# A change to a kernel

A Trainium2 kernel in raw Bass. Each change is traced through the code before it is run; then its result is given, and at the end why.

## The inputs

From the reference program:

~~~python
kernel_name = 'mk_xattn_ffn_d1_seqx_r4_c6ec25'
~~~

The reference program's inputs, by name, type and shape:

~~~text
x: float32 [16, 128, 256]
ctx_1024: float32 [16, 128, 256]
L0_xattn_wqg: float32 [256]
L0_xattn_bqg: float32 [256]
L0_xattn_wkg: float32 [256]
L0_xattn_bkg: float32 [256]
L0_xattn_wvg: float32 [256]
L0_xattn_bvg: float32 [256]
L0_xattn_wql: float32 [256]
L0_xattn_bql: float32 [256]
L0_xattn_wkl: float32 [256]
L0_xattn_bkl: float32 [256]
L0_xattn_wvl: float32 [256]
L0_xattn_bvl: float32 [256]
L0_xattn_wp: float32 [256]
L0_xattn_bp: float32 [256]
L0_ffn_gate_w: float32 [256, 8]
L0_ffn_w1: float32 [8, 256, 1024]
L0_ffn_b1: float32 [8, 1024]
L0_ffn_w2: float32 [8, 1024, 256]
L0_ffn_b2: float32 [8, 256]
~~~

## The kernel

This version passes the check below. Parts that the changes do not touch are left out, as marked.

~~~python
from contextlib import ExitStack
import concourse.bass as bass
from concourse import mybir
ALU = mybir.AluOpType
ACT = mybir.ActivationFunctionType
AX = mybir.AxisListType
F32 = mybir.dt.float32
I32 = mybir.dt.int32
BF16 = mybir.dt.bfloat16
F16 = mybir.dt.float16
P = 128
EPS = 1e-5
BIG = 3.0e38
PARAMS = 20
def after(eng, sem, value):
    if value > 0:
        eng.wait_ge(sem, value)
def xattn_moe_kernel(nc, x, ctx_in, ctx_t, q_rows, ck, vcol, bias9, gate, w1, b1x, w2, out):
    T, _, D = x.shape
    E = w1.shape[0]
    C = D // P
    F = w1.shape[2] // C
    FC = F // P
    NH = 4
    HD = D // NH
    TOKENS = T * P
    NB = 2 * TOKENS // P + E - 1
    ROWS = TOKENS + P
    SCALE = float(D) ** -0.5
    XSCALE = 256.0
    WSCALE = 2.0 ** 14
    NV = 4
    xn_dram = nc.dram_tensor("xn_rows", (ROWS, D + E), F32, kind="Internal").ap()
    with ExitStack() as ctx:
        def sb(name, shape, dt=F32):
            return ctx.enter_context(nc.sbuf_tensor(name, shape, dt))
        def sem(name):
            return ctx.enter_context(nc.semaphore(name))
        PIECE = 1024
        HALF = 2 * PIECE
        SLOT = 4 * PIECE
        SPARE = E
        W = sb("W", [P, E + 1, SLOT])
# ... lines 44 to 47 left out
        wsq = sb("wsq", [P, 3 * E])
# ... lines 49 to 55 left out
        EXPP = sb("EXPP", [P, E, PARAMS])
        slot_par = sb("slot_par", [P, E + 1, PARAMS])
        XP = sb("XP", [P, 3, PARAMS])
        XR = sb("XR", [P, 2 * HALF])
        X = XR[:, 0:T * D].rearrange("p (t d) -> p t d", t=T)
        XS = XR[:, :].rearrange("p (n x) -> p n x", n=2)
        XW = [XS[:, n, :].bitcast(F16).rearrange("p (c r f) -> p c r f", c=C, r=2) for n in range(2)]
        def carver(whole):
            used = [0]
            def piece(*shape):
                n = 1
                for s in shape:
                    n *= s
                a = whole[:, used[0]:used[0] + n]
                used[0] += n
                names = "abcd"[:len(shape)]
                return a.rearrange(f"p ({' '.join(names)}) -> p {' '.join(names)}", **dict(zip(names, shape)))
            return piece
# ... lines 74 to 77 left out
        CX = early(NV, D)
# ... lines 79 to 81 left out
        GROUP = 8
# ... lines 83 to 85 left out
        KW = att(2, D)
        KB = att(2, D)
# ... lines 88 to 92 left out
        vT = att(NV, NH, P)
# ... lines 94 to 109 left out
        XG = rout(3, D + E)
        XT = rout(2 * C * P)[:, :].bitcast(F16).rearrange("p (n r c t) -> p n r c t", n=2, r=2, c=C)
# ... lines 112 to 114 left out
        Y = rout(2, D)
        iotaBX = shared[:, 6400:6400 + NB * T].bitcast(F16).rearrange("p (b t) -> p b t", b=NB)
# ... lines 117 to 119 left out
        V = late(NB * T)[:, :].bitcast(F16).rearrange("p (b t) -> p b t", b=NB)
# ... lines 121 to 123 left out
        ones32 = sb("ones32", [P, P])
# ... lines 125 to 128 left out
        GW = sb("GW", [P, C, E])
        vcols = sb("vcols", [P, 2 * NH + C])
        half = sb("half", [P, 1])
# ... lines 132 to 137 left out
        rs2 = sb("rs2", [P, 2, 2])
# ... lines 139 to 172 left out
        ps = [ctx.enter_context(nc.psum_tensor(f"bank{n}", [P, 512], F32)) for n in range(8)]
        pS = [ps[n][:, 0:4 * HD].rearrange("p (c g e) -> p c g e", c=C, g=2) for n in range(2)]
        ex = [ps[n][:, 4 * HD:8 * HD].rearrange("p (a e) -> p a e", e=HD) for n in range(2)]
        QW = ps[2][:, :].rearrange("p (g d) -> p g d", g=2)
        QB = ps[3][:, :].rearrange("p (g d) -> p g d", g=2)
        pAT = ps[4][:, 0:D].rearrange("p (c d) -> p c d", c=C)
        pO = ps[5][:, 0:D]
        pL = ps[6][:, 0:T * E].rearrange("p (t e) -> p t e", e=E)
        pXT = ps[6][:, 2 * P:2 * P + D].rearrange("p (c n) -> p c n", c=C)
        pBack = ps[5][:, 0:T * E]
        pCount = ps[5][:, T * E:2 * T * E]
        pGram = ps[7][:, :].rearrange("p (e f) -> p e f", f=P)
        pGram2 = [ps[n][:, 0:P] for n in range(3)]
        pSum = ps[7][:, 0:3 * E]
        pTok = ps[4][:, 0:NB]
        pHT = [[ps[2 * n + m][:, :].rearrange("p (c n) -> p c n", n=P) for m in range(2)] for n in range(2)]
        pY = [ps[4][:, 0:D], ps[5][:, 0:D]]
        pGT = ps[6][:, 0:D].rearrange("p (c n) -> p c n", c=C)
        x_in = [sem(f"x_in{n}") for n in range(5)]
        c_in = [sem(f"c_in{n}") for n in range(NV)]
        vt_in = [sem(f"vt_in{n}") for n in range(NV)]
        rows_in, v_in, g_in, b1_in, bias_in = (sem("rows_in"), sem("v_in"), sem("g_in"), sem("b1_in"), sem("bias_in"))
        w_in = [sem(f"w_in{n}") for n in range(4)]
# ... lines 196 to 200 left out
        x1_out = sem("x1_out")
        filled, made, eye_step = sem("filled"), sem("made"), sem("eye_step")
        spread, wp_ok = sem("spread"), sem("wp_ok")
        kw_in, kb_in = sem("kw_in"), sem("kb_in")
        b1sq_ok, gram_ok, trace_ok = sem("b1sq_ok"), sem("gram_ok"), sem("trace_ok")
        gram2_ok, trace2_ok = sem("gram2_ok"), sem("trace2_ok")
        wsum_mm, scale_step, scale1_ok = sem("wsum_mm"), sem("scale_step"), sem("scale1_ok")
        wsum2_mm, scale2_step, scale2_ok = sem("wsum2_mm"), sem("scale2_step"), sem("scale2_ok")
        st1a, st1, rs1a, rs1_ok = sem("st1a"), sem("st1"), sem("rs1a"), sem("rs1_ok")
        st2a, st2, rs2a, rs2b, rs2_ok = sem("st2a"), sem("st2"), sem("rs2a"), sem("rs2b"), sem("rs2_ok")
        var_last, inv_last = sem("var_last"), sem("inv_last")
        qmul, q_ok, kmul, k_ok = sem("qmul"), sem("q_ok"), sem("kmul"), sem("k_ok")
        s_ok, max_ok, exp_ok, inv_ok, pr_ok = sem("s_ok"), sem("max_ok"), sem("exp_ok"), sem("inv_ok"), sem("pr_ok")
        vt_ok, at_ok, as_ok, o_ok, x1_ok = sem("vt_ok"), sem("at_ok"), sem("as_ok"), sem("o_ok"), sem("x1_ok")
        xn_ok, xt_ok, xts_ok, l_ok = sem("xn_ok"), sem("xt_ok"), sem("xts_ok"), sem("l_ok")
        route = sem("route")
        gap_ok, gate_exp, mask_ok, rank_ok = sem("gap_ok"), sem("gate_exp"), sem("mask_ok"), sem("rank_ok")
# ... lines 218 to 227 left out
        waited_sp, waited_act = sem("waited_sp"), sem("waited_act")
        FIRST, LAST = -2, T + 4
        CONVERTED = 4 * E
        MADE = 10
        FETCH = (0, 1, 2, 4, 5, 6, 8, 9, 10, 12, 13, 14, 15, 16, 17, 18)
        PRODUCT = (3, 4, 5, 7, 8, 9, 11, 12)
        SUMS1 = 14
        def rs1_calls(t):
            return 1 if t == 0 else 2 + t // 4
        def piece(slot, n, part=None):
            at = n * PIECE
            if part is None:
                return W[:, slot, at:at + PIECE]
            return Wh[:, slot, 2 * at + part * PIECE:2 * at + (part + 1) * PIECE]
        def whole(a):
            return a.rearrange("p a x -> p (a x)")
        def params_of(b):
            return slot_par[:, SPARE, :] if b < 4 else XP[:, b % 3, :]
        def par_uses(b):
            return (b - 4) // 3 + 1
        block = ctx.enter_context(nc.Block())
        @block.sync
        def _(sp):
            def load_x(a, b, n):
                sp.dma_start(X[:, a:b, :], x[a:b].rearrange("t p d -> p t d")).then_inc(x_in[n], 16)
            def load_ctx(t):
                sp.dma_start(CX[:, t % NV, :], ctx_in[t]).then_inc(c_in[t % NV], 16)
            def load_vt(t):
                sp.dma_start(vT[:, t % NV].rearrange("p h n -> p (h n)"), ctx_t[t]).then_inc(vt_in[t % NV], 16)
            load_x(0, 1, 0)
            load_ctx(0)
# ... lines 259 to 323 left out
        def _(pool):
            pool.dma_start(vcols[:, :], vcol).then_inc(v_in, 16)
            pool.dma_start(GW[:, :, :].rearrange("p c e -> p (c e)"), gate).then_inc(g_in, 16)
            pool.dma_start(EXPP[:, :, :], b1x).then_inc(b1_in, 16)
            pool.wait_ge(filled, 11)
            pool.affine_select(out=ident[:, :], in_=ident[:, :], compare_op=ALU.not_equal, fill=1.0, base=0,
                               pattern=[[-1, P]], channel_multiplier=1).then_inc(made, 1)
            pool.affine_select(out=notri[:, :], in_=notri[:, :], compare_op=ALU.is_ge, fill=-1.0, base=-1,
                               pattern=[[1, P]], channel_multiplier=-1).then_inc(made, 1)
            pool.iota(iotaE[:, :], pattern=[[1, E]], base=-E, channel_multiplier=0,
                      allow_small_or_imprecise_dtypes=True).then_inc(made, 1)
            pool.iota(iota8[:, :], pattern=[[1, E]], base=0, channel_multiplier=0,
                      allow_small_or_imprecise_dtypes=True).then_inc(made, 1)
            pool.iota(slotno[:, :], pattern=[[0, 1]], base=0, channel_multiplier=1,
                      allow_small_or_imprecise_dtypes=True).then_inc(made, 1)
            pool.iota(tokid[:, :, :], pattern=[[0, 2], [P, T]], base=-TOKENS, channel_multiplier=1,
                      allow_small_or_imprecise_dtypes=True).then_inc(made, 1)
            def attention(i):
                t = i - 2
                if 0 <= t < T - 2:
                    n = t % 2
                    var, mean, inv, nmr = mv2[:, n, 1:2], mv2[:, n, 0:1], rs2[:, n, 0:1], rs2[:, n, 1:2]
                    pool.wait_ge(st2, t + 1)
                    after(pool, xn_ok, t - 1)
                    pool.tensor_tensor(inv, var, eps[:, :], ALU.add).then_inc(rs2a, 1)
                    pool.wait_ge(rs2a, t + 1)
                    pool.tensor_tensor(inv, inv, half[:, :], ALU.pow).then_inc(rs2b, 1)
                    pool.wait_ge(rs2b, t + 1)
                    pool.tensor_scalar(nmr, mean, inv, -1.0, ALU.mult, ALU.mult).then_inc(rs2_ok, 1)
                t = i + 2
                for t in (0, 1) if i == FIRST else (t,) if 1 < t < T else ():
                    pool.wait_ge(c_in[t % NV], 16 * (t // NV + 1))
                    if t == 0:
                        factors(0, 1)
                        pool.wait_ge(kw_in, 16)
                    after(pool, s_ok, t - 1)
                    c = CX[:, t % NV, :].rearrange("p (o d) -> p o d", o=1).broadcast_to([P, 2, D])
                    pool.tensor_tensor(k[:, t % 2], c, KW, ALU.mult).then_inc(kmul, 1)
                    if t == 0:
                        pool.wait_ge(kb_in, 16)
                    pool.wait_ge(kmul, t + 1)
                    pool.tensor_tensor(k[:, t % 2], k[:, t % 2], KB, ALU.add).then_inc(k_ok, 1)
                for at, a, b in ((-2, 1, 4), (1, 4, 8), (5, 8, 12), (9, 12, 16)):
                    if i == at:
                        factors(a, b)
            calls = [0]
            def factors(a, b):
                calls[0] += 1
                inv = rs1[:, a:b]
                pool.wait_ge(st1, b)
                pool.tensor_tensor(inv, mv1[:, a:b, 1:2].rearrange("p t o -> p (t o)"),
                                   eps[:, :].broadcast_to([P, b - a]), ALU.add).then_inc(rs1a, 1)
                pool.wait_ge(rs1a, calls[0])
                pool.tensor_tensor(inv, inv, half[:, :].broadcast_to([P, b - a]), ALU.pow).then_inc(rs1_ok, 1)
            for i in range(FIRST, T):
                attention(i)
            pool.iota(iotaB128[:, :], pattern=[[P, NB]], base=0, channel_multiplier=0,
                      allow_small_or_imprecise_dtypes=True).then_inc(made, 1)
            pool.iota(eyeE[:, :, :], pattern=[[1, E], [-1, E]], base=0, channel_multiplier=0,
                      allow_small_or_imprecise_dtypes=True).then_inc(eye_step, 1)
            pool.wait_ge(eye_step, 1)
            pool.tensor_scalar(eyeE[:, :, :], eyeE[:, :, :], 0.0, None, ALU.is_equal).then_inc(made, 1)
            pool.wait_ge(bias_placed, 16 * 3)
            pool.iota(iotaR, pattern=[[1, P], [0, GROUP]], base=0, channel_multiplier=0,
                      allow_small_or_imprecise_dtypes=True).then_inc(made, 1)
            for t in range(T - 2, T):
                pool.wait_ge(var_last, t - T + 3)
                pool.tensor_tensor(rs2[:, t % 2, 0:1], rs2[:, t % 2, 0:1], half[:, :], ALU.pow).then_inc(inv_last, 1)
                if t == T - 2:
                    pool.iota(iotaBX, pattern=[[1, NB], [0, 2 * T]], base=0, channel_multiplier=0,
                              allow_small_or_imprecise_dtypes=True).then_inc(made, 1)
            pool.wait_ge(mask_ok, 1)
            pool.wait_ge(gate_exp, 1)
            pool.tensor_tensor(tmpB, mk[1], ew.rearrange("p (t o) -> p t o", o=1).broadcast_to([P, T, E]), ALU.mult)\
                .then_inc(comb_step, 1)
            pool.wait_ge(comb_step, 1)
            pool.tensor_tensor(tmpB, tmpB, mk[0], ALU.add).then_inc(comb_step, 1)
            pool.wait_ge(comb_step, 2)
            pool.wait_ge(den_ok, 2)
# ... lines 403 to 410 left out
            for i in range(-2, NB + 2):
# ... lines 412 to 419 left out
                if 0 <= b:
                    after(pool, added, 16 * b)
                    pool.wait_ge(ys_ok, b + 1)
                    pool.indirect_dma_start(out=out,
                                            out_offset=bass.IndirectOffsetOnAxis(ap=row_of[:, b:b + 1], axis=0),
                                            in_=Y[:, b % 2, :], in_offset=None, compute_op=ALU.add,
                                            bounds_check=ROWS - 1, oob_is_err=True).then_inc(added, 16)
        @block.scalar
        def _(act):
# ... lines 429 to 431 left out
            act.wait_ge(v_in, 16)
            act.activation(vcols[:, 2 * NH:], vcols[:, 2 * NH:], ACT.Copy, scale=2.0).then_inc(wp_ok, 1)
            def normalised(t):
                if 0 <= t < T - 2:
                    act.wait_ge(rs2_ok, t + 1)
                    after(act, xn_out[t % NV], 16 * (t // NV))
                    after(act, xt_ok, t - NV + 1)
                    act.activation(xn[:, t % NV, :], X[:, t, :], ACT.Identity, bias=rs2[:, t % 2, 1:2],
                                   scale=rs2[:, t % 2, 0:1]).then_inc(xn_ok, 1)
            def transposed(t):
                if 0 <= t < T:
                    act.wait_ge(xt_ok, t + 1)
                    after(act, l_ok, t)
                    act.activation(xnT, pXT, ACT.Copy).then_inc(xts_ok, 1)
            def copied(t):
                if 0 <= t < T:
                    act.wait_ge(at_ok, t + 1)
                    after(act, o_ok, t)
                    act.activation(aT, pAT, ACT.Copy).then_inc(as_ok, 1)
            def exponentials(t):
                if 0 <= t < T:
                    n = t % 2
                    act.wait_ge(max_ok, t + 1)
                    for a in range(4):
                        act.activation(ex[n][:, a, :], pS[n][:, a // 2, a % 2, :], ACT.Exp, bias=nmax[:, n, a:a + 1],
                                       accum_out=rsum[:, n, a:a + 1]).then_inc(exp_ok, 1)
            def values(t):
                if 0 <= t < T:
                    act.wait_ge(vt_in[t % NV], 16 * (t // NV + 1))
                    for h in range(NH):
                        act.activation(vT[:, t % NV, h, :], vT[:, t % NV, h, :], ACT.Identity,
                                       bias=vcols[:, NH + h:NH + h + 1], scale=vcols[:, h:h + 1]).then_inc(vt_ok, 1)
            for i in range(FIRST, T - 2):
                copied(i - 1)
                exponentials(i)
                normalised(i - 2)
                transposed(i - 3)
                values(i + 1)
            copied(T - 3)
            exponentials(T - 2)
            exponentials(T - 1)
            normalised(T - 4)
            transposed(T - 5)
            copied(T - 2)
            values(T - 1)
            copied(T - 1)
            transposed(T - 4)
            normalised(T - 3)
            transposed(T - 3)
            transposed(T - 2)
            def square_sums(e):
                act.wait_ge(gram2_ok, e + 1)
                act.activation(pGram2[e % 3], pGram2[e % 3], ACT.Relu, accum_out=wsq[:, 2 * E + e:2 * E + e + 1])\
                   .then_inc(trace2_ok, 1)
            def high(n, src, dst, scales):
                act.activation(whole(piece(dst, n, 0)), whole(piece(src, n)), ACT.Copy,
                               scale=scales).then_inc(high_ok, 1)
            def params(src, dst):
                act.activation(slot_par[:, dst, :], EXPP[:, src, :], ACT.Copy).then_inc(param_ok, 1)
            def biases(src, dst):
                act.activation(B2s[0:3, dst, :], B2[0:3, src, :], ACT.Copy, scale=y_scale[0:3, src]).then_inc(b2_ok, 1)
            square_sums(0)
            transposed(T - 1)
            for e in range(1, 4):
                square_sums(e)
            act.wait_ge(gap_ok, 1)
            act.activation(ew, sel, ACT.Exp).then_inc(gate_exp, 1)
            act.wait_ge(gate_exp, 1)
            act.activation(idle[:, :], sel[:, 0:1], ACT.Gelu).then_inc(gelu_set, 1)
            for e in range(4, E):
                square_sums(e)
            act.wait_ge(comb_ok, 1)
            act.dma_start(xn_dram[0:TOKENS, D:D + E].rearrange("(t p) e -> p t e", p=P), comb).then_inc(comb_out, 16)
            act.wait_ge(scale1_ok, 3)
            act.wait_ge(perm_ok, 1)
            act.wait_ge(bias_placed, 16 * 3)
            act.wait_ge(bias_zero, 3)
            for n in range(NV):
                act.wait_ge(xn_out[n], 16 * (T // NV))
            held = {"src": bass.ds(act.value_load(perm[0:1, 1:2], min_val=0, max_val=E - 1), 1)}
            spare_slot = slice(SPARE, SPARE + 1)
            for n in range(2):
                high(n, held["src"], spare_slot, wscale[:, 0, held["src"]])
            act.wait_ge(scale2_ok, 3)
            act.wait_ge(ohr_ok, 2 * T // GROUP)
            params(held["src"], spare_slot)
            for n in range(2, 4):
                high(n, held["src"], spare_slot, wscale[:, 1, held["src"]])
            for i in range(-1, NB + 1):
                b = i + 1
# ... lines 522 to 559 left out
        def _(dve):
            def col(a):
                return a.rearrange("p (e o) -> p e o", o=1).broadcast_to([P, E, E])
            def stats(t):
                dve.bn_stats(st6[:, 0, t % 2, :], X[:, t, :]).then_inc(st1a, 1)
            def aggregate(t):
                dve.wait_ge(st1a, t + 1)
                dve.bn_aggr(mv1[:, t, :], st6[:, 0, t % 2, :]).then_inc(st1, 1)
            def traces(r):
                dve.wait_ge(gram_ok, 4 * (r + 1))
                dve.tensor_reduce(wsq[:, 4 * r:4 * r + 4], pGram, AX.X, ALU.max).then_inc(trace_ok, 1)
            dve.memset(ones32[:, :], 1.0).then_inc(filled, 1)
            dve.memset(scale_row, SCALE).then_inc(filled, 1)
            dve.memset(half[:, :], -0.5).then_inc(filled, 1)
            dve.memset(eps[:, :], EPS).then_inc(filled, 1)
            dve.memset(pr, 0.0).then_inc(filled, 1)
# ... lines 576 to 596 left out
            def power_of(cols, step, first):
                bits = wpow2[:, cols]
                dve.tensor_scalar(bits, wsum[:, cols].bitcast(I32), 0x7F800000, 1, ALU.bitwise_and, ALU.arith_shift_right)\
                   .then_inc(step, 1)
                dve.wait_ge(step, first + 1)
                dve.tensor_scalar(bits, bits, -1.0, float(0x5F000000), ALU.mult, ALU.add).then_inc(step, 1)
                dve.wait_ge(step, first + 2)
                dve.tensor_scalar(bits, bits, 0x7F800000, None, ALU.bitwise_and).then_inc(step, 1)
                dve.wait_ge(step, first + 3)
                dve.tensor_scalar(winv[:, cols], bits, -1.0, float(0x7F000000), ALU.mult, ALU.add).then_inc(step, 1)
            up, down = wpow2[:, :].bitcast(F32), winv[:, :].bitcast(F32)
            def scales_of_first():
                dve.wait_ge(wsum_mm, 1)
                dve.tensor_scalar(wsum[:, 0:2 * E], pSum[:, 0:2 * E], 1e-30, None, ALU.max).then_inc(scale_step, 1)
                dve.wait_ge(scale_step, 1)
                dve.scalar_tensor_tensor(out=wsum[:, E:2 * E], in0=wsum[:, 0:E], scalar=float(D), in1=wsum[:, E:2 * E],
                                         op0=ALU.mult, op1=ALU.add).then_inc(scale_step, 1)
                dve.wait_ge(scale_step, 2)
                power_of(slice(0, 2 * E), scale_step, 2)
                dve.tensor_scalar(wscale[:, 0, :], up[:, 0:E], WSCALE, None, ALU.mult).then_inc(scale1_ok, 1)
                dve.tensor_scalar(EXPP[:, :, HSC], up[:, E:2 * E], WSCALE, None, ALU.mult).then_inc(scale1_ok, 1)
                dve.wait_ge(scale_step, 6)
                dve.tensor_scalar(EXPP[:, :, HUN], down[:, 0:E], 1.0 / (WSCALE * XSCALE), None, ALU.mult)\
                   .then_inc(scale1_ok, 1)
            def scales_of_second():
                dve.wait_ge(wsum2_mm, 1)
                dve.tensor_scalar(wsum[:, 2 * E:], pSum[:, 2 * E:], 1e-30, None, ALU.max).then_inc(scale2_step, 1)
                dve.wait_ge(scale2_step, 1)
                power_of(slice(2 * E, 3 * E), scale2_step, 1)
                dve.tensor_scalar(wscale[:, 1, :], up[:, 2 * E:], WSCALE, None, ALU.mult).then_inc(scale2_ok, 1)
                dve.scalar_tensor_tensor(out=y_scale[:, :], in0=up[:, 2 * E:], scalar=WSCALE * WSCALE,
                                         in1=up[:, E:2 * E], op0=ALU.mult, op1=ALU.mult).then_inc(scale2_ok, 1)
                dve.wait_ge(scale2_step, 5)
                dve.scalar_tensor_tensor(out=y_unscale[:, :], in0=down[:, 2 * E:], scalar=1.0 / (WSCALE * WSCALE),
                                         in1=down[:, E:2 * E], op0=ALU.mult, op1=ALU.mult).then_inc(scale2_step, 1)
                dve.wait_ge(scale2_step, 6)
                dve.tensor_tensor(EXPP[:, :, PICK:PICK + E], eyeE[:, :, :], col(y_unscale[:, :]), ALU.mult)\
                   .then_inc(scale2_ok, 1)
            def scaled_q(tq):
                dve.wait_ge(spread, 1)
                after(dve, q_ok, tq)
                dve.scalar_tensor_tensor(out=qu, in0=X[:, tq:tq + 1, :].broadcast_to([P, 2, D]),
                                         scalar=mv1[:, tq, 0:1], in1=QW,
                                         op0=ALU.subtract, op1=ALU.mult).then_inc(qmul, 1)
            def affine_q(tq):
                after(dve, s_ok, tq - 1)
                dve.wait_ge(qmul, tq + 1)
                dve.wait_ge(rs1_ok, rs1_calls(tq))
                dve.wait_ge(spread, 2)
                dve.scalar_tensor_tensor(out=q[:, tq % 2], in0=qu, scalar=rs1[:, tq:tq + 1],
                                         in1=QB, op0=ALU.mult, op1=ALU.add).then_inc(q_ok, 1)
            def largest(t):
                n = t % 2
                dve.wait_ge(s_ok, t + 1)
                after(dve, exp_ok, 4 * (t - 1))
                dve.tensor_reduce(nmax[:, n, :], pS[n].rearrange("p c g e -> p (c g) e"), AX.X, ALU.max,
                                  negate=True).then_inc(max_ok, 1)
            scaled_q(0)
            affine_q(0)
# ... lines 656 to 660 left out
            largest(0)
            def normalised(t):
                dve.wait_ge(inv_last, t - T + 3)
                dve.wait_ge(xn_ok, t)
                dve.wait_ge(xn_out[t % NV], 16 * (t // NV))
                dve.wait_ge(xt_ok, t - NV + 1)
                dve.scalar_tensor_tensor(out=xn[:, t % NV, :], in0=X[:, t, :], scalar=mv2[:, t % 2, 0:1],
                                         in1=rs2[:, t % 2, 0:1].broadcast_to([P, D]),
                                         op0=ALU.subtract, op1=ALU.mult).then_inc(xn_ok, 1)
            for i in range(FIRST, T + 1):
# ... lines 671 to 688 left out
                if i == 3:
                    dve.wait_ge(b1_in, 16)
                    dve.tensor_tensor(b1sq[:, :, :], EXPP[:, :, 0:FC], EXPP[:, :, 0:FC], ALU.mult).then_inc(b1sq_ok, 1)
                    dve.wait_ge(b1sq_ok, 1)
                    dve.tensor_reduce(wsq[:, E:2 * E], b1sq[:, :, :], AX.X, ALU.add).then_inc(b1sq_ok, 1)
                if 0 <= t < T:
                    dve.wait_ge(exp_ok, 4 * (t + 1))
# ... lines 696 to 700 left out
                    for c in range(C):
                        dve.scalar_tensor_tensor(out=pr[:, n, 2 * c:2 * c + 2, :], in0=ex[n][:, 2 * c:2 * c + 2, :],
                                                 scalar=vcols[:, 2 * NH + c:2 * NH + c + 1],
                                                 in1=rinv[:, n, 2 * c:2 * c + 2].rearrange("p (a o) -> p a o", o=1)
                                                 .broadcast_to([P, 2, HD]),
                                                 op0=ALU.mult, op1=ALU.mult).then_inc(pr_ok, 1)
                t, n = i - 1, (i - 1) % 2
                if i == T:
                    normalised(T - 2)
                if 0 <= t < T:
                    dve.wait_ge(o_ok, t + 1)
                    dve.tensor_tensor(X[:, t, :], pO, X[:, t, :], ALU.add).then_inc(x1_ok, 1)
                    dve.wait_ge(x1_ok, t + 1)
                    after(dve, st2, t - 1)
                    dve.bn_stats(st6[:, 1, t % 2, :], X[:, t, :]).then_inc(st2a, 1)
                    dve.wait_ge(st2a, t + 1)
                    after(dve, xn_ok, t - 1)
                    after(dve, rs2_ok, min(t - 1, T - 2))
                    dve.bn_aggr(mv2[:, t % 2, :], st6[:, 1, t % 2, :]).then_inc(st2, 1)
                    if t >= T - 2:
                        dve.wait_ge(st2, t + 1)
                        dve.tensor_tensor(rs2[:, n, 0:1], mv2[:, n, 1:2], eps[:, :], ALU.add).then_inc(var_last, 1)
            normalised(T - 1)
            scales_of_first()
            steps = [0]
            def chain(ins):
                ins.then_inc(route, 1)
                steps[0] += 1
                dve.wait_ge(route, steps[0])
            def beside(ins):
                ins.then_inc(route, 1)
                steps[0] += 1
            def row(a):
                return a.rearrange("p (o e) -> p o e", o=1).broadcast_to([P, E, E])
            def two_best(logits, a, b):
                def over(v):
                    return v.rearrange("p (t o) -> p t o", o=1).broadcast_to([P, b - a, E])
                number = iotaE[:, :].rearrange("p (o e) -> p o e", o=1).broadcast_to([P, b - a, E])
                hit, rest = tmpA[:, a:b, :], tmpB[:, a:b, :]
                for n in range(2):
# ... lines 741 to 746 left out
                    if n == 0:
                        chain(dve.scalar_tensor_tensor(out=rest, in0=mark, scalar=-BIG, in1=logits,
                                                       op0=ALU.mult, op1=ALU.add))
                        logits = rest
            dve.wait_ge(made, 6)
            dve.wait_ge(l_ok, T)
            two_best(pL, 0, T)
            dve.tensor_tensor(chosen[:, :].rearrange("p (t e) -> p t e", e=E), mk[0], mk[1], ALU.add).then_inc(mask_ok, 1)
            dve.tensor_tensor(sel, m12[:, 1, :], m12[:, 0, :], ALU.subtract).then_inc(gap_ok, 1)
            dve.wait_ge(rank_ok, 1)
# ... lines 757 to 761 left out
            dve.wait_ge(gate_exp, 1)
            dve.tensor_scalar(den, ew, 1.0, None, ALU.add).then_inc(den_ok, 1)
            chain(dve.tensor_scalar(cnt_blk[:, :], cnt_i[:, :], -P, None, ALU.bitwise_and))
            dve.wait_ge(den_ok, 1)
# ... lines 766 to 790 left out
            for n in range(NV):
                dve.wait_ge(xn_out[n], 16 * (T // NV))
            dve.wait_ge(made, MADE)
            chain(dve.tensor_tensor(ohB, iotaBX, blk_h[:, :].rearrange("p (o t) -> p o t", o=1)
                                    .broadcast_to([P, NB, N2]), ALU.is_equal))
# ... lines 796 to 802 left out
            chain(dve.tensor_scalar(tv[:, :], pTok, 0.0, slotno[:, 0:1], ALU.is_ge, ALU.mult))
            dve.scalar_tensor_tensor(out=row_of[:, :], in0=pTok, scalar=float(TOKENS), in1=tv[:, :],
                                     op0=ALU.add, op1=ALU.add).then_inc(tok_ok, 1)
            def low(n, src, dst, scales):
                dve.scalar_tensor_tensor(out=whole(piece(dst, n, 1)), in0=whole(piece(src, n)), scalar=scales,
                                         in1=whole(piece(dst, n, 0)), op0=ALU.mult, op1=ALU.subtract).then_inc(low_ok, 1)
            scales_of_second()
            held = {"src": bass.ds(dve.value_load(perm[0:1, 1:2], min_val=0, max_val=E - 1), 1)}
            spare_slot = slice(SPARE, SPARE + 1)
            for n in range(2):
                dve.wait_ge(high_ok, n + 1)
                low(n, held["src"], spare_slot, wscale[:, 0, held["src"]])
            def slots_of_blocks():
                def by_rank(a):
                    return a.rearrange("p (o j) -> p o j", o=1).broadcast_to([P, NB, E - 1])
                chain(dve.tensor_tensor(ends[:, :], offs[:, :], cnt_blk[:, :], ALU.add))
                beside(dve.tensor_tensor(eqm, eqr, row(ends[:, :]), ALU.mult))
                chain(dve.tensor_tensor(step_e[:, 0:E - 1], permf[:, 1:E], permf[:, 0:E - 1], ALU.subtract))
                chain(dve.tensor_reduce(endr[:, :], eqm, AX.X, ALU.add))
                chain(dve.tensor_tensor(crossed, iotaB128[:, :].rearrange("p (b o) -> p b o", o=1).broadcast_to([P, NB, E - 1]),
                                        by_rank(endr[:, 0:E - 1]), ALU.is_ge))
                chain(dve.tensor_tensor(crossed, crossed, by_rank(step_e[:, 0:E - 1]), ALU.mult))
                chain(dve.tensor_reduce(slot_of[:, :], crossed, AX.X, ALU.add))
                dve.tensor_scalar(wslot[:, :], slot_of[:, :], float(SPARE), None, ALU.add).then_inc(wslot_ok, 1)
            for i in range(-1, NB + 1):
                b = i + 1
# ... lines 829 to 842 left out
                if 0 <= b < NB:
# ... lines 844 to 846 left out
                    for m in range(2):
# ... lines 848 to 852 left out
                        dve.scalar_tensor_tensor(out=hb[:, part, :], in0=pHT[n][m],
                                                 scalar=par[:, HUN:HUN + 1],
                                                 in1=par[:, 4 * m:4 * m + 4].rearrange("p (c o) -> p c o", o=1)
                                                 .broadcast_to([P, 4, P]),
                                                 op0=ALU.mult, op1=ALU.add).then_inc(hb_ok, 1)
                        if m == 0:
                            dve.wait_ge(xg_ok[b % 3], 16 * (b // 3 + 1))
# ... lines 860 to 867 left out
                    dve.wait_ge(pick_ok, b + 1)
                    dve.tensor_reduce(w_of[:, b:b + 1], picks[:, n, :], AX.X, ALU.add).then_inc(got_w, 1)
                    for m in range(2):
                        part = slice(4 * m, 4 * m + 4)
# ... lines 872 to 878 left out
        def _(pe):
            def squares(to, w):
                pe.wait_ge(w_in[w % 4], 16 * (w // 4 + 1))
                for j in range(2 * PIECE // P):
                    at = (w // E) * HALF + j * P
                    cols = Wtop[:, w % E, at:at + P, 1:2].rearrange("p x o -> p (x o)")
                    mm = pe.matmul(to, cols, cols, start=(j == 0), stop=(j == 2 * PIECE // P - 1))
                return mm
            def keep_busy(to, n):
                for _ in range(n):
                    pe.matmul(to, ones[:, :], ones[:, :], start=True, stop=True)
            def squares_of_second(e):
                after(pe, trace2_ok, e - 2)
                squares(pGram2[e % 3], E + e).then_inc(gram2_ok, 1)
            def scores(t):
                if 0 <= t < T:
                    n = t % 2
                    pe.wait_ge(q_ok, t + 1)
                    pe.wait_ge(k_ok, t + 1)
                    after(pe, pr_ok, 2 * (t - 1))
                    for c in range(C):
                        for g in range(2):
                            for h in range(2):
                                ch = slice(c * P + h * HD, c * P + (h + 1) * HD)
                                mm = pe.matmul(pS[n][h * HD:(h + 1) * HD, c, g, :], q[:, n, g, ch], k[:, n, g, ch],
                                               start=True, stop=True)
                    mm.then_inc(s_ok, 1)
            def weights_turned(t):
                if 0 <= t < T:
                    pe.wait_ge(pr_ok, 2 * (t + 1))
                    after(pe, as_ok, t)
                    for c in range(C):
                        mm = pe.transpose(pAT[:, c, :], pr[:, t % 2, 2 * c:2 * c + 2, :].rearrange("p g e -> p (g e)"),
                                          ident[:, :])
                    mm.then_inc(at_ok, 1)
            def attended(t):
                if 0 <= t < T:
                    pe.wait_ge(as_ok, t + 1)
                    pe.wait_ge(vt_ok, 4 * (t + 1))
                    after(pe, x1_ok, t)
                    if t == 0:
                        pe.wait_ge(bias_placed, 16 * 3)
                    pe.matmul(pO, ones3[:, :], B2[:, E, :], start=True, stop=False)
                    for h in range(NH):
                        mm = pe.matmul(pO[:, h * HD:(h + 1) * HD], vT[:, t % NV, h, :],
                                       aT[:, h // 2, (h % 2) * HD:(h % 2 + 1) * HD], start=False, stop=(h == NH - 1))
                    mm.then_inc(o_ok, 1)
            def rows_turned(t):
                if 0 <= t < T:
                    pe.wait_ge(xn_ok, t + 1)
                    after(pe, xts_ok, t)
                    for c in range(C):
                        mm = pe.transpose(pXT[:, c, :], xn[:, t % NV, c * P:(c + 1) * P], ident[:, :])
                    mm.then_inc(xt_ok, 1)
            def logits_of(t):
                if 0 <= t < T:
                    pe.wait_ge(xts_ok, t + 1)
                    if t == 0:
                        pe.wait_ge(g_in, 16)
                    for c in range(C):
                        mm = pe.matmul(pL[:, t, :], xnT[:, c, :], GW[:, c, :], start=(c == 0), stop=(c == C - 1))
                    mm.then_inc(l_ok, 1)
            pe.wait_ge(filled, 2)
            pe.wait_ge(rows_in, 16)
            for n in range(2):
                pe.matmul(ps[2 + n][:, :], scale_row, rows[:, 2 * n * D:(2 * n + 2) * D], start=True, stop=True)\
                  .then_inc(spread, 1)
            pe.wait_ge(made, 1)
            pe.wait_ge(filled, 8)
            keep_busy(pAT[:, 0, :], 26)
            for i in range(FIRST, T - 1):
                scores(i + 1)
                if i < 0:
                    keep_busy(pAT[:, 0, :], 16)
                rows_turned(i - 3)
                attended(i - 1)
                if i in PRODUCT:
                    w = PRODUCT.index(i)
                    after(pe, trace_ok, w // 4)
                    squares(pGram[:, w % 4, :], w).then_inc(gram_ok, 1)
                elif 0 <= i < SUMS1:
                    keep_busy(pAT[:, 0, :], 18)
                elif i == SUMS1:
                    pe.wait_ge(trace_ok, 2)
                    pe.wait_ge(b1sq_ok, 2)
                    pe.matmul(pSum[:, 0:2 * E], ones32[:, :], wsq[:, 0:2 * E], start=True, stop=True).then_inc(wsum_mm, 1)
                    keep_busy(pAT[:, 0, :], 12)
                logits_of(i - 3)
                weights_turned(i)
            rows_turned(T - 4)
            attended(T - 2)
            weights_turned(T - 1)
            keep_busy(pGram2[2], 6)
            logits_of(T - 4)
            rows_turned(T - 3)
            attended(T - 1)
            squares_of_second(0)
            logits_of(T - 3)
            rows_turned(T - 2)
            keep_busy(pGram2[2], 6)
            logits_of(T - 2)
            squares_of_second(1)
            rows_turned(T - 1)
            keep_busy(pGram2[2], 6)
            logits_of(T - 1)
            for e in range(2, 4):
                squares_of_second(e)
            pe.wait_ge(made, 6)
            pe.wait_ge(mask_ok, 1)
            by_expert = chosen[:, :].rearrange("p (t e) -> p e t", e=E)
            pe.matmul(pBack, notri[:, :], by_expert, start=True, stop=True)
            pe.matmul(pCount, ones[:, :], by_expert, start=True, stop=True).then_inc(rank_ok, 1)
            for e in range(4, E):
                squares_of_second(e)
            pe.wait_ge(trace2_ok, E)
            pe.matmul(pSum[:, 2 * E:], ones32[:, :], wsq[:, 2 * E:], start=True, stop=True).then_inc(wsum2_mm, 1)
            keep_busy(pGram2[0], 16)
            pe.wait_ge(v_ok, 1)
            for t in range(2 * T):
                if t % GROUP == 0:
                    pe.wait_ge(ohr_ok, t // GROUP + 1)
                pe.matmul(pTok, ohR[:, t // GROUP, :, t % GROUP], V[:, :, t], start=(t == 0), stop=(t == 2 * T - 1))\
                  .then_inc(table_mm, 1)
            keep_busy(pGram2[0], 40)
            for i in range(-1, NB + 1):
                b = i + 1
                if b < NB:
                    pe.wait_ge(xg_ok[b % 3], 16 * (b // 3 + 1))
                    after(pe, gts_ok, b)
                    for c in range(C):
                        mm = pe.transpose(pGT[:, c, :], XG[:, b % 3, c * P:(c + 1) * P], ident[:, :])
                    mm.then_inc(gt_ok, 1)
                    if b == 0:
                        keep_busy(pGram2[0], 12)
                b = i - 1
                if 0 <= b < 4:
                    slot = slice(SPARE, SPARE + 1)
                elif b >= 4:
                    if b == 4:
                        pe.wait_ge(wslot_ok, 1)
# ... lines 1019 to 1039 left out
                if 0 <= b:
# ... lines 1041 to 1051 left out
                    pe.matmul(pY[n], ones3[:, :], B2s[:, slot, :].rearrange("p a d -> p (a d)"),
                              start=False, stop=True).then_inc(y_ok, 1)
def kernel(**inputs):
    import numpy as _np
# ... lines 1056 to 1060 left out
    T, N, D = x.shape
# ... lines 1062 to 1065 left out
    E, _, F = w1.shape
    def by_head(a, b):
        return _np.concatenate([a.reshape(4, D // 4).T, b.reshape(4, D // 4).T], axis=0)
# ... lines 1069 to 1071 left out
    laid = {
# ... lines 1073 to 1076 left out
        "ck": _np.tile(_np.concatenate([att[s] for s in ("wkg", "wkl", "bkg", "bkl")])[None, :], (N, 1)),
# ... lines 1078 to 1087 left out
    for name, a in laid.items():
        a = _np.ascontiguousarray(a)
        arrays[f"in_{name}"] = a
        args.append(nc.dram_tensor(f"in_{name}", a.shape, _mybir.dt.from_np(a.dtype), kind="ExternalInput").ap())
    args.append(nc.dram_tensor("out_0", (T * N + N, D), _mybir.dt.float32, kind="ExternalOutput").ap())
# ... lines 1093 to 1096 left out
~~~

## The check

Each version is built for the chip and then run in the instruction-level simulator with its race detector on. The run must end, and the outputs must be finite and agree with the reference within bounds. A version can fail by a data race, a semaphore race, a deadlock, NaN or inf, wrong values, a read of memory that it has not written, or a refusal by the build. The simulator fills memory that was never written with NaN and refuses most reads of bytes that still belong to an earlier tile.

## Change 1, to the kernel above

~~~diff
--- before.py
+++ after.py
@@ -183,6 +183,7 @@
         pCount = ps[5][:, T * E:2 * T * E]
         pGram = ps[7][:, :].rearrange("p (e f) -> p e f", f=P)
         pGram2 = [ps[n][:, 0:P] for n in range(3)]
+        pIdle = ps[3][:, 0:P]
         pSum = ps[7][:, 0:3 * E]
         pTok = ps[4][:, 0:NB]
         pHT = [[ps[2 * n + m][:, :].rearrange("p (c n) -> p c n", n=P) for m in range(2)] for n in range(2)]
@@ -208,7 +209,7 @@
         wsum2_mm, scale2_step, scale2_ok = sem("wsum2_mm"), sem("scale2_step"), sem("scale2_ok")
         st1a, st1, rs1a, rs1_ok = sem("st1a"), sem("st1"), sem("rs1a"), sem("rs1_ok")
         st2a, st2, rs2a, rs2b, rs2_ok = sem("st2a"), sem("st2"), sem("rs2a"), sem("rs2b"), sem("rs2_ok")
-        var_last, inv_last = sem("var_last"), sem("inv_last")
+        var_last, inv_last, vt_last = sem("var_last"), sem("inv_last"), sem("vt_last")
         qmul, q_ok, kmul, k_ok = sem("qmul"), sem("q_ok"), sem("kmul"), sem("k_ok")
         s_ok, max_ok, exp_ok, inv_ok, pr_ok = sem("s_ok"), sem("max_ok"), sem("exp_ok"), sem("inv_ok"), sem("pr_ok")
         vt_ok, at_ok, as_ok, o_ok, x1_ok = sem("vt_ok"), sem("at_ok"), sem("as_ok"), sem("o_ok"), sem("x1_ok")
@@ -231,7 +232,6 @@
         MADE = 10
         FETCH = (0, 1, 2, 4, 5, 6, 8, 9, 10, 12, 13, 14, 15, 16, 17, 18)
         PRODUCT = (3, 4, 5, 7, 8, 9, 11, 12)
-        SUMS1 = 14
         def rs1_calls(t):
             return 1 if t == 0 else 2 + t // 4
         def piece(slot, n, part=None):
@@ -375,23 +375,27 @@
                                    eps[:, :].broadcast_to([P, b - a]), ALU.add).then_inc(rs1a, 1)
                 pool.wait_ge(rs1a, calls[0])
                 pool.tensor_tensor(inv, inv, half[:, :].broadcast_to([P, b - a]), ALU.pow).then_inc(rs1_ok, 1)
-            for i in range(FIRST, T):
+            for i in range(FIRST, T - 1):
                 attention(i)
+            pool.wait_ge(vt_in[(T - 1) % NV], 16 * ((T - 1) // NV + 1))
+            for h in range(NH):
+                pool.tensor_scalar(vT[:, (T - 1) % NV, h, :], vT[:, (T - 1) % NV, h, :], vcols[:, h:h + 1],
+                                   vcols[:, NH + h:NH + h + 1], ALU.mult, ALU.add).then_inc(vt_last, 1)
+            attention(T - 1)
             pool.iota(iotaB128[:, :], pattern=[[P, NB]], base=0, channel_multiplier=0,
                       allow_small_or_imprecise_dtypes=True).then_inc(made, 1)
             pool.iota(eyeE[:, :, :], pattern=[[1, E], [-1, E]], base=0, channel_multiplier=0,
                       allow_small_or_imprecise_dtypes=True).then_inc(eye_step, 1)
             pool.wait_ge(eye_step, 1)
             pool.tensor_scalar(eyeE[:, :, :], eyeE[:, :, :], 0.0, None, ALU.is_equal).then_inc(made, 1)
+            for t in range(T - 2, T):
+                pool.wait_ge(var_last, t - T + 3)
+                pool.tensor_tensor(rs2[:, t % 2, 0:1], rs2[:, t % 2, 0:1], half[:, :], ALU.pow).then_inc(inv_last, 1)
             pool.wait_ge(bias_placed, 16 * 3)
             pool.iota(iotaR, pattern=[[1, P], [0, GROUP]], base=0, channel_multiplier=0,
                       allow_small_or_imprecise_dtypes=True).then_inc(made, 1)
-            for t in range(T - 2, T):
-                pool.wait_ge(var_last, t - T + 3)
-                pool.tensor_tensor(rs2[:, t % 2, 0:1], rs2[:, t % 2, 0:1], half[:, :], ALU.pow).then_inc(inv_last, 1)
-                if t == T - 2:
-                    pool.iota(iotaBX, pattern=[[1, NB], [0, 2 * T]], base=0, channel_multiplier=0,
-                              allow_small_or_imprecise_dtypes=True).then_inc(made, 1)
+            pool.iota(iotaBX, pattern=[[1, NB], [0, 2 * T]], base=0, channel_multiplier=0,
+                      allow_small_or_imprecise_dtypes=True).then_inc(made, 1)
             pool.wait_ge(mask_ok, 1)
             pool.wait_ge(gate_exp, 1)
             pool.tensor_tensor(tmpB, mk[1], ew.rearrange("p (t o) -> p t o", o=1).broadcast_to([P, T, E]), ALU.mult)\
@@ -470,15 +474,15 @@
             copied(T - 3)
             exponentials(T - 2)
             exponentials(T - 1)
+            copied(T - 2)
             normalised(T - 4)
             transposed(T - 5)
-            copied(T - 2)
-            values(T - 1)
             copied(T - 1)
             transposed(T - 4)
             normalised(T - 3)
             transposed(T - 3)
             transposed(T - 2)
+            transposed(T - 1)
             def square_sums(e):
                 act.wait_ge(gram2_ok, e + 1)
                 act.activation(pGram2[e % 3], pGram2[e % 3], ACT.Relu, accum_out=wsq[:, 2 * E + e:2 * E + e + 1])\
@@ -490,15 +494,13 @@
                 act.activation(slot_par[:, dst, :], EXPP[:, src, :], ACT.Copy).then_inc(param_ok, 1)
             def biases(src, dst):
                 act.activation(B2s[0:3, dst, :], B2[0:3, src, :], ACT.Copy, scale=y_scale[0:3, src]).then_inc(b2_ok, 1)
-            square_sums(0)
-            transposed(T - 1)
-            for e in range(1, 4):
+            for e in range(4):
                 square_sums(e)
             act.wait_ge(gap_ok, 1)
             act.activation(ew, sel, ACT.Exp).then_inc(gate_exp, 1)
             act.wait_ge(gate_exp, 1)
             act.activation(idle[:, :], sel[:, 0:1], ACT.Gelu).then_inc(gelu_set, 1)
-            for e in range(4, E):
+            for e in range(4, E - 2):
                 square_sums(e)
             act.wait_ge(comb_ok, 1)
             act.dma_start(xn_dram[0:TOKENS, D:D + E].rearrange("(t p) e -> p t e", p=P), comb).then_inc(comb_out, 16)
@@ -512,6 +514,8 @@
             spare_slot = slice(SPARE, SPARE + 1)
             for n in range(2):
                 high(n, held["src"], spare_slot, wscale[:, 0, held["src"]])
+            for e in range(E - 2, E):
+                square_sums(e)
             act.wait_ge(scale2_ok, 3)
             act.wait_ge(ohr_ok, 2 * T // GROUP)
             params(held["src"], spare_slot)
@@ -705,8 +709,6 @@
                                                  .broadcast_to([P, 2, HD]),
                                                  op0=ALU.mult, op1=ALU.mult).then_inc(pr_ok, 1)
                 t, n = i - 1, (i - 1) % 2
-                if i == T:
-                    normalised(T - 2)
                 if 0 <= t < T:
                     dve.wait_ge(o_ok, t + 1)
                     dve.tensor_tensor(X[:, t, :], pO, X[:, t, :], ALU.add).then_inc(x1_ok, 1)
@@ -720,6 +722,7 @@
                     if t >= T - 2:
                         dve.wait_ge(st2, t + 1)
                         dve.tensor_tensor(rs2[:, n, 0:1], mv2[:, n, 1:2], eps[:, :], ALU.add).then_inc(var_last, 1)
+            normalised(T - 2)
             normalised(T - 1)
             scales_of_first()
             steps = [0]
@@ -806,12 +809,12 @@
             def low(n, src, dst, scales):
                 dve.scalar_tensor_tensor(out=whole(piece(dst, n, 1)), in0=whole(piece(src, n)), scalar=scales,
                                          in1=whole(piece(dst, n, 0)), op0=ALU.mult, op1=ALU.subtract).then_inc(low_ok, 1)
-            scales_of_second()
             held = {"src": bass.ds(dve.value_load(perm[0:1, 1:2], min_val=0, max_val=E - 1), 1)}
             spare_slot = slice(SPARE, SPARE + 1)
             for n in range(2):
                 dve.wait_ge(high_ok, n + 1)
                 low(n, held["src"], spare_slot, wscale[:, 0, held["src"]])
+            scales_of_second()
             def slots_of_blocks():
                 def by_rank(a):
                     return a.rearrange("p (o j) -> p o j", o=1).broadcast_to([P, NB, E - 1])
@@ -914,7 +917,10 @@
             def attended(t):
                 if 0 <= t < T:
                     pe.wait_ge(as_ok, t + 1)
-                    pe.wait_ge(vt_ok, 4 * (t + 1))
+                    if t < T - 1:
+                        pe.wait_ge(vt_ok, 4 * (t + 1))
+                    else:
+                        pe.wait_ge(vt_last, 4)
                     after(pe, x1_ok, t)
                     if t == 0:
                         pe.wait_ge(bias_placed, 16 * 3)
@@ -946,7 +952,7 @@
             pe.wait_ge(made, 1)
             pe.wait_ge(filled, 8)
             keep_busy(pAT[:, 0, :], 26)
-            for i in range(FIRST, T - 1):
+            for i in range(FIRST, T - 2):
                 scores(i + 1)
                 if i < 0:
                     keep_busy(pAT[:, 0, :], 16)
@@ -956,50 +962,57 @@
                     w = PRODUCT.index(i)
                     after(pe, trace_ok, w // 4)
                     squares(pGram[:, w % 4, :], w).then_inc(gram_ok, 1)
-                elif 0 <= i < SUMS1:
+                elif i >= 0:
                     keep_busy(pAT[:, 0, :], 18)
-                elif i == SUMS1:
-                    pe.wait_ge(trace_ok, 2)
-                    pe.wait_ge(b1sq_ok, 2)
-                    pe.matmul(pSum[:, 0:2 * E], ones32[:, :], wsq[:, 0:2 * E], start=True, stop=True).then_inc(wsum_mm, 1)
-                    keep_busy(pAT[:, 0, :], 12)
                 logits_of(i - 3)
                 weights_turned(i)
+            scores(T - 1)
+            rows_turned(T - 5)
+            attended(T - 3)
+            pe.wait_ge(trace_ok, 2)
+            pe.wait_ge(b1sq_ok, 2)
+            pe.matmul(pSum[:, 0:2 * E], ones32[:, :], wsq[:, 0:2 * E], start=True, stop=True).then_inc(wsum_mm, 1)
+            keep_busy(pIdle, 12)
+            weights_turned(T - 2)
+            keep_busy(pIdle, 8)
+            attended(T - 2)
+            logits_of(T - 5)
             rows_turned(T - 4)
-            attended(T - 2)
+            keep_busy(pIdle, 6)
             weights_turned(T - 1)
-            keep_busy(pGram2[2], 6)
             logits_of(T - 4)
+            keep_busy(pIdle, 6)
+            attended(T - 1)
             rows_turned(T - 3)
-            attended(T - 1)
-            squares_of_second(0)
+            keep_busy(pIdle, 14)
             logits_of(T - 3)
             rows_turned(T - 2)
-            keep_busy(pGram2[2], 6)
+            keep_busy(pIdle, 8)
             logits_of(T - 2)
-            squares_of_second(1)
             rows_turned(T - 1)
-            keep_busy(pGram2[2], 6)
+            keep_busy(pIdle, 8)
             logits_of(T - 1)
-            for e in range(2, 4):
+            for e in range(4):
                 squares_of_second(e)
             pe.wait_ge(made, 6)
             pe.wait_ge(mask_ok, 1)
             by_expert = chosen[:, :].rearrange("p (t e) -> p e t", e=E)
             pe.matmul(pBack, notri[:, :], by_expert, start=True, stop=True)
             pe.matmul(pCount, ones[:, :], by_expert, start=True, stop=True).then_inc(rank_ok, 1)
-            for e in range(4, E):
+            for e in range(4, E - 2):
                 squares_of_second(e)
-            pe.wait_ge(trace2_ok, E)
-            pe.matmul(pSum[:, 2 * E:], ones32[:, :], wsq[:, 2 * E:], start=True, stop=True).then_inc(wsum2_mm, 1)
-            keep_busy(pGram2[0], 16)
+            keep_busy(pIdle, 36)
             pe.wait_ge(v_ok, 1)
             for t in range(2 * T):
                 if t % GROUP == 0:
                     pe.wait_ge(ohr_ok, t // GROUP + 1)
                 pe.matmul(pTok, ohR[:, t // GROUP, :, t % GROUP], V[:, :, t], start=(t == 0), stop=(t == 2 * T - 1))\
                   .then_inc(table_mm, 1)
-            keep_busy(pGram2[0], 40)
+            for e in range(E - 2, E):
+                squares_of_second(e)
+            pe.wait_ge(trace2_ok, E)
+            pe.matmul(pSum[:, 2 * E:], ones32[:, :], wsq[:, 2 * E:], start=True, stop=True).then_inc(wsum2_mm, 1)
+            keep_busy(pIdle, 12)
             for i in range(-1, NB + 1):
                 b = i + 1
                 if b < NB:
@@ -1009,7 +1022,7 @@
                         mm = pe.transpose(pGT[:, c, :], XG[:, b % 3, c * P:(c + 1) * P], ident[:, :])
                     mm.then_inc(gt_ok, 1)
                     if b == 0:
-                        keep_busy(pGram2[0], 12)
+                        keep_busy(pIdle, 12)
                 b = i - 1
                 if 0 <= b < 4:
                     slot = slice(SPARE, SPARE + 1)
~~~

### Trace

Step 1, the diff in order.
- `pIdle = ps[3][:, 0:P]`, a new view of the bank that holds `QB` and `pHT[1][1]`.
- New semaphore `vt_last`; `SUMS1` removed.
- Pool: the loop stops at T-2. Four `tensor_scalar` calls on `vT` slot (T-1)%NV come next, then `attention(T-1)`. The `inv_last` loop moves ahead of `iotaR`, and `iotaBX` goes last.
- Scalar: `copied(T-2)` earlier, `values(T-1)` gone, `transposed(T-1)` before `square_sums(0)`, `square_sums(E-2..E-1)` after the first two `high`.
- Vector: `normalised(T-2)` after the loop, `scales_of_second()` after the first two `low`.
- PE: `attended(T-1)` waits `vt_last`; the tail is unrolled; idle matmuls go to `pIdle`; the last two squares and the second sum follow the table.

The `factors` ranges end at 16, so T=16. PRODUCT has eight entries, squared in two groups of four traces, so E=8.

Step 2, `pIdle` against `QB`. Does a PE write hit ps[3] while Vector reads it? `affine_q(tq)` reads `QB` and increments `q_ok`. The first `keep_busy(pIdle, 12)` comes after `scores(15)`, whose `pe.wait_ge(q_ok, t + 1)` needs 16. All sixteen `affine_q` have completed by then. The last idle burst, at `if b == 0`, is in trip i=-1, before any block's `pHT[1][1]` is produced. No reader of ps[3] is live between.

Step 3, Pool's new operands. `vcols` is loaded under `v_in`, and no printed Pool line waits on `v_in`. Is the read ordered? `attention(14)` handles t=12 and runs `after(pool, xn_ok, 11)`; Scalar increments `xn_ok` after `act.wait_ge(v_in, 16)`. That gives an order through Scalar. The columns read, h and NH+h, lie below 2*NH, so Scalar's scaling of `vcols[:, 2 * NH:]` does not touch them. Two pointer scalars of one tensor share a dtype, everything is in SBUF, and `ALU.mult, ALU.add` equals the removed `scale`, `bias`.

Step 4, `vT` slot 3. Pool waits `vt_in[3]` at 16*(15//4+1)=64, the value that `values(15)` used. The four calls touch separate heads. PE waits `vt_last` 4, so all four have completed. `attended(14)` still wants `vt_ok` 60; `values(14)` runs in Scalar's last loop trip (i=13) and brings exactly 60. No printed line wants 64. The sync queue's waits are left out (lines 259 to 323), so their counts rest unseen.

Step 5, can the load of slot 3 depend on what Pool now holds back? Of the attention trips, Pool delays only `attention(15)`, which gives `rs2_ok` 14, since k(15) was made in `attention(13)`. In the old order `values(15)` stood before `normalised(13)`, so `xn_ok` 14 already came after that load. The same direction remains.

Step 6, the tail across queues.
PE: scores 15, rows 11, attended 13, sum, weights 14, attended 14, logits 11, rows 12, weights 15, logits 12, attended 15, rows 13, logits 13, rows 14, logits 14, rows 15, logits 15.
Scalar: copied 13, exp 14, exp 15, copied 14, normalised 12, transposed 11, copied 15, transposed 12, normalised 13, transposed 13, 14, 15.
- rows 11 needs `xn_ok` 12 and `xts_ok` 11; both come from Scalar's trip i=13.
- weights 14 needs `pr_ok` 30, thus `exp_ok` 60, thus exp 14. copied 14 follows with `o_ok` 14 from attended 13.
- logits 11 needs transposed 11, after normalised 12, which needs `rs2_ok` 13 from `attention(14)`. Satisfied without later PE work.
- copied 15 needs `at_ok` 16 and `o_ok` 15; weights 15 and attended 14 both precede logits 12 on PE. transposed 12 then needs rows 12, also earlier.
- rows 13 needs `xn_ok` 14 from normalised 13 with `rs2_ok` 14.
No cycle appears.

Step 7, Vector at i=16. x1(15) needs `o_ok` 16, and attended 15 needs `x1_ok` 15 from trip 15. The aggregate then waits `xn_ok` 14 and `rs2_ok` 14, both supplied by Scalar and Pool without `normalised(14)`. That later call waits `inv_last` 1; Pool reaches it after `attention(15)` with `var_last` 1 from trip 15. It reads `mv2` and `rs2` slot 0, while t=15 uses slot 1. Moving it loses nothing.

Step 8, the iotas. `made` still counts 7 `iotaB128`, 8 `eyeE`, 9 `iotaR`, 10 `iotaBX`. `iotaR` and `iotaBX` now follow `var_last` 2, after x1(15), so any overlay on attention buffers is freed more surely than before. The `bias_placed` wait moves behind `inv_last` but stays ahead of `iotaR`.

Step 9, bank ps[6], shared by `pL` and `pXT`. logits t waits `xts_ok` t+1, and rows t+1 comes after it; in the unrolled tail the two still alternate (11, 12, 12, 13, 13, ...). Scalar's copy is finished before PE writes the bank again.

Step 10, squares of the second weights. e=0 writes ps[0] and e=1 ps[1], after weights 15 waited `pr_ok` 32, so the `ex` readers are finished. e=2 uses ps[2], whose `QW` readers precede `q_ok` 16. e=6 waits `trace2_ok` 4, covering e=3 on ps[0]; e=7 waits 5, covering e=4 on ps[1]. The first sum keeps `trace_ok` 2 and `b1sq_ok` 2 before writing ps[7].

Step 11, the deferred sum. PE finishes the table, then squares 6 and 7, then waits `trace2_ok` 8. Scalar gives those after `high` 0 and 1, which need `scale1_ok`, `perm_ok`, the DMAs and nothing of scale2. Vector runs tok, then `low` 0 and 1 on `high_ok` 1 and 2 with `wscale[:, 0, ...]`, then waits `wsum2_mm`. Scalar then waits `scale2_ok` 3 before `params` and the use of `wscale[:, 1, ...]`. The chain is acyclic. PE's sum writes ps[7] long after `scales_of_first` read it; `mask_ok`, on the same Vector queue, lies between.

Step 12, weights overwritten before squares 6 and 7? The first `high` and `low` write only `SPARE`, slot 8, while the squares read slots 0 to 7. Scalar's later writes follow `square_sums(7)`, and Vector's follow `wsum2_mm`, both after those matmuls. The table reads ps[4]; copied 15 is long done.

Step 13, weighing. No fault was met. The riskiest new access is Pool's `vcols` read without its own `v_in` wait; `after(pool, xn_ok, t - 1)` closes it. Next is `pIdle` over `QB`, closed by `pe.wait_ge(q_ok, t + 1)` in `scores(T - 1)`. The unseen sync waits are the residue. The forecast is that the version passes.

Verdict before the run: it passes the check (chance of passing: 87 in 100).

### Result

The version passed the check. It also gave the right result on a Trainium2 chip.

## Why change 1 passed

A near version deadlocked:

~~~text
DeadlockException: Deadlock detected!
simulate(): machine quiescent with 54 timeline(s) still parked — deadlock:
  core 0 I-216: parked on SemWait { wait: SyncWait { sync_type: semaphore, id: 194, ant_name: Some("wslot_ok"), wait_mode: sem_ge_imm, wait_value: Some(1), wait_reg: None }, receive_overhead_ns: 0 }
  core 0 I-2186: parked on SemWait { wait: SyncWait { sync_type: semaphore, id: 187, ant_name: Some("mask_ok"), wait_mode: sem_ge_imm, wait_value: Some(1), wait_reg: None }, receive_overhead_ns: 8 }
[cut]
~~~

From that version to this one (the hunks that bear on the fault; 5 others are left out):

~~~diff
--- before.py
+++ after.py
@@ -483,4 +483,5 @@
             transposed(T - 3)
             transposed(T - 2)
+            transposed(T - 1)
             def square_sums(e):
                 act.wait_ge(gram2_ok, e + 1)
@@ -494,7 +495,5 @@
             def biases(src, dst):
                 act.activation(B2s[0:3, dst, :], B2[0:3, src, :], ACT.Copy, scale=y_scale[0:3, src]).then_inc(b2_ok, 1)
-            square_sums(0)
-            transposed(T - 1)
-            for e in range(1, 4):
+            for e in range(4):
                 square_sums(e)
             act.wait_ge(gap_ok, 1)
@@ -974,23 +973,23 @@
             pe.wait_ge(b1sq_ok, 2)
             pe.matmul(pSum[:, 0:2 * E], ones32[:, :], wsq[:, 0:2 * E], start=True, stop=True).then_inc(wsum_mm, 1)
-            keep_busy(pGram2[2], 12)
+            keep_busy(pIdle, 12)
             weights_turned(T - 2)
-            keep_busy(pGram2[2], 8)
+            keep_busy(pIdle, 8)
             attended(T - 2)
             logits_of(T - 5)
             rows_turned(T - 4)
-            keep_busy(pGram2[2], 6)
+            keep_busy(pIdle, 6)
             weights_turned(T - 1)
             logits_of(T - 4)
-            keep_busy(pGram2[2], 6)
+            keep_busy(pIdle, 6)
             attended(T - 1)
             rows_turned(T - 3)
-            keep_busy(pGram2[2], 14)
+            keep_busy(pIdle, 14)
             logits_of(T - 3)
             rows_turned(T - 2)
-            keep_busy(pGram2[2], 8)
+            keep_busy(pIdle, 8)
             logits_of(T - 2)
             rows_turned(T - 1)
-            keep_busy(pGram2[2], 8)
+            keep_busy(pIdle, 8)
             logits_of(T - 1)
             for e in range(4):
~~~

The easiest break was the order of second-weight squares and last transposes across PE and Scalar. PE now runs `logits_of(T - 1)` before `for e in range(4):` `squares_of_second(e)`. `logits_of(15)` waits `xts_ok` 16, which only Scalar's `transposed(T - 1)` supplies. `square_sums(0)` waits `gram2_ok` 1, which the later squares supply. Scalar's new `transposed(T - 1)` ahead of `for e in range(4):` keeps both queues in one order.

The near version kept `square_sums(0)` before `transposed(T - 1)` although PE already had all squares after `logits_of(T - 1)`. Scalar then waits for `gram2_ok`, PE for `xts_ok`, each held behind the other. `l_ok` never reaches 16, Vector stays before `mask_ok`, and the `wslot_ok` increment, later on Vector, is never reached. The parked waits on `mask_ok` and `wslot_ok` fit as followers; the cut message does not name the pair, but the printed lines of both queues show the whole cycle.

The earlier kernel allowed the old Scalar order because its PE issued `squares_of_second(0)` before `logits_of(T - 3)`. The rule comes from the code: each queue meets its waits in program order. The diff's `pIdle` edits form no part of that cycle.

The trace in hindsight. The forecast was right. Step 6 decided it: its Scalar list ends "transposed 13, 14, 15" and its PE list ends with logits 15, which is the order that avoids the near version's cycle. Its written checks stop at rows 13, though; the pair `xts_ok` 16 against `gram2_ok` 1 is never set out, and step 13 calls another access the riskiest. No step that the forecast rests on is false. Step 12 has one slip, "The table reads ps[4]": the table matmuls write `pTok` in that bank, and Vector reads it; the order it argues from still holds. The counts hold on recount: `vt_in` 64, `vt_ok` 60, `pr_ok` 30, `rs2_ok` 13 and 14, `trace2_ok` 4 and 5, `made` 10. Step 4 rested on left-out sync waits, and step 12 on the left-out definition of `Wtop`; the passes in the simulator and on the chip settle those doubts for this version.

To carry over. When work on one queue is moved past a wait on another queue's result, list both queues' waits to the very last trip, and check that the other queue does not produce that result behind a wait on the moved work.
